# Spin-field attention layer, then latent causal attention and routed experts

A Trainium2 kernel in raw Bass, and a series of changes to it. Each change is traced through the code, then its result is given.

The first layer works over 16 blocks of 128 tokens: TensorE makes scores, the Vector engine finds row maxima, ScalarE exponentiates, and the resulting field passes through a tanh into `th`, which Pool adds to `X` in place (`X1 = X`) before two normalisations into `Y` and `YR`. The second layer is causal attention with 16 heads over a latent key, followed by a routed expert layer. `plan_layers` writes one list of steps, and TensorE, ScalarE, Vector and Pool each follow it in the same order, after a short list `early` that TensorE, ScalarE and Pool thread into the first layer's loop. The engines are ordered by counting semaphores alone. PSUM scratch turns are numbered in `turn`: TensorE raises `filled` once per turn, and the reader named in `EMPTIES` (`gate` stands for ScalarE's `gc` copy) raises its own count when it has read the bank.

## The inputs

The reference program's inputs, by name, type and shape:

~~~text
L0_attn_x: float32 [1, 2048, 128]
L0_attn_W_spin: float32 [128, 128]
L0_attn_b_spin: float32 [128]
L0_attn_W_global: float32 [128, 128]
L0_attn_W_J: float32 [128, 128]
L0_attn_beta: float32 [1]
L0_ffn_w_ln1: float32 [128]
L0_ffn_Wq: float32 [128, 1024]
L0_ffn_Wkva: float32 [128, 48]
L0_ffn_Wkvb: float32 [16, 512]
L0_ffn_Wo: float32 [1024, 128]
L0_ffn_w_ln2: float32 [128]
L0_ffn_Wgate: float32 [128, 8]
L0_ffn_expert_bias: float32 [8]
L0_ffn_Wg: float32 [8, 128, 64]
L0_ffn_Wu: float32 [8, 128, 64]
L0_ffn_Wd: float32 [8, 64, 128]
L0_ffn_sWg: float32 [1, 128, 64]
L0_ffn_sWu: float32 [1, 128, 64]
L0_ffn_sWd: float32 [1, 64, 128]
~~~

## The kernel

This version passes the check below. Parts that the changes do not touch are left out, as marked.

~~~python
from contextlib import ExitStack
import concourse.bass as bass
from concourse import mybir
from concourse.alu_op_type import AluOpType as ALU
F32 = mybir.dt.float32
F32R = mybir.dt.float32r
U32 = mybir.dt.uint32
ACT = mybir.ActivationFunctionType
AX = mybir.AxisListType
P = 128
N = 2048
NB = N // P
GB = 4
NG = NB // GB
BANK = 512
H = 16
HG = 4
LAT = 16
ROPE = 32
NOPE = 32
KD = LAT + ROPE
VW = 32
EXPERT_BLOCKS = ((0, 4), (4, 4), (8, 4), (12, 3), (15, 1))
E = 8
EI = 64
EPS = 1e-5
BIG = 1e30
SCALE_A = 1.0 / float(P) ** 0.5
SCALE_B = 0.125
SLOTS = 16
AV_LAG = 3
Y_LAG = 2
PREP = 50
X_LAG = 8
ROW_LAG = 2
NM_LEAD = 6
ST_BANKS = (0, 1)
MX_BANKS = (2, 4, 5)
SB, MB = len(ST_BANKS), len(MX_BANKS)
def key_blocks(i):
    return [i] + list(range(i))
EARLY = 8
EMPTIES = {"lt": "dve", "xr": "act", "qp": "act", "tq": "act", "tk": "act", "nm": "act", "yt": "dve", "yn": "act", "yo": "dve",
           "hx": "act", "lg": "dve", "eg": "gate", "eu": "dve", "ec": "dve", "ed": "dve"}
def plan_layers():
    def project(i):
        return [("xr", i), ("qp", i, 0), ("qp", i, 1)]
    def stack(i):
        return [("tk", i)] + [("tq", i, g) for g in range(4)]
    def maxima(i):
        return [("mx", i, h, c) for h in range(H) for c in range(i // 4 + 1)]
    def experts(t):
        steps = [("hx", t), ("lg", t), ("eg", t, 0), ("lx", t), ("eu", t, 0), ("ra", t), ("rb", t), ("rt", t), ("eg", t, 1), ("eu", t, 1)]
        steps += [("eg", t, 2), ("eu", t, 2), ("ec", t, 0), ("eg", t, 3), ("eu", t, 3), ("ec", t, 1), ("eg", t, 4), ("eu", t, 4)]
        return steps + [("ec", t, 2), ("ec", t, 3), ("ed", t)]
    early = {}
    for n, steps in ((10, project(0)), (11, project(1) + stack(0)), (12, project(2) + stack(1)), (13, project(3) + stack(2))):
        for m, step in enumerate(steps):
            early[n, m] = step
    first, second = maxima(0), maxima(1)
    plan = []
    for n in range(NB // 2):
        plan += [("lf", n)] + first[2 * n:2 * n + 2]
    plan.append(("nr", 0))
    for n in range(NB // 2):
        plan += [("lf", NB // 2 + n)] + second[2 * n:2 * n + 2]
        if n == 1:
            plan.append(("nm", 0))
    plan += [("nr", 1), ("st", 0, 0, 0), ("nm", 1)]
    late = []
    slot = 0
    side = []
    for i in range(NB):
        tiles = [(g, j) for j in key_blocks(i) for g in range(4)]
        count = len(tiles)
        y_lag = min(Y_LAG, i + 1)
        by = max(1, count - NM_LEAD, count * 6 // 10)
        maxi = maxima(i + 1) if 1 <= i < NB - 1 else []
        if i < 2:
            maxi = maxima(2)[:H // 2] if i == 0 else maxima(2)[H // 2:]
        prep = (stack(i + 2) if 1 <= i < NB - 2 else []) + (project(i + 3) if 1 <= i < NB - 3 else [])
        prep_by = max(1, count * PREP // 100)
        starts = [first for first, _ in EXPERT_BLOCKS]
        if i in starts[1:]:
            t, start = starts.index(i) - 1, slot + AV_LAG + 4 * Y_LAG + X_LAG
            end = slot + 4 * sum(range(i + 1, i + 1 + EXPERT_BLOCKS[t + 1][1])) - 4
            steps = experts(t)
            side = [(start + (end - start) * n // len(steps), step) for n, step in enumerate(steps)]
        for n, (g, j) in enumerate(tiles):
            if slot > 0:
                plan.append(("st", i, g, j))
            if g == 3:
                wait = AV_LAG + (4 if j == i and i > 0 else 0)
                late.append((slot + wait, len(late), ("av", i, j)))
            if n == count - 1:
                for m, kind in enumerate(("yt", "yn", "yo")):
                    late.append((slot + AV_LAG + (m + 1) * y_lag, 99, (kind, i)))
            plan += [x[2] for x in sorted(late) if x[0] <= slot]
            late = [x for x in late if x[0] > slot]
            plan += maxi[min(n, by) * len(maxi) // by:min(n + 1, by) * len(maxi) // by]
            if n + 1 == by and maxi and i > 0:
                plan.append(("nr", i + 1))
            if n + 1 == min(by + ROW_LAG, count) and maxi and i > 0:
                plan.append(("nm", i + 1))
            plan += prep[min(n, prep_by) * len(prep) // prep_by:min(n + 1, prep_by) * len(prep) // prep_by]
            plan += [step for at, step in side if at == slot]
            if i == 0 and n == 1:
                plan += [("lt",), ("lh",)]
            if i == 8 and n == 24:
                plan.append(("ln",))
            if i == 8 and n == 31:
                plan.append(("ly",))
            slot += 1
    plan += [x[2] for x in sorted(late)] + experts(len(EXPERT_BLOCKS) - 1)
    spaced, gate, turns = [], None, 0
    for step in plan:
        turns += step[0] in EMPTIES
        if gate and (turns == 2 or step == ("eu",) + gate):
            spaced.append(("gc",) + gate)
            gate = None
        spaced.append(step)
        if gate and step[0] == "st":
            spaced.append(("gc",) + gate)
            gate = None
        if step[0] == "eg":
            gate, turns = step[1:], 0
    return early, spaced
def build(nc, x, w_spin, b_spin, w_global, w_j, beta, w_ln1, w_ln2, w_nope, w_all, w_kv, w_out,
          w_gate, e_bias, w_eg, w_eu, w_ed, w_sd, ident, future, iota, cos, sin, out):
    early, plan = plan_layers()
    turn, emptied, tally = {}, [], {"act": 0, "dve": 0, "gate": 0}
    all_steps = [early[at] for at in sorted(early)] + plan
    max_no, tile_no, av_no = {}, {}, {}
    for step in all_steps:
        if step[0] in EMPTIES:
            who = EMPTIES[step[0]]
            tally[who] += 1
            turn[step] = len(emptied)
            emptied.append((who, tally[who]))
        elif step[0] == "mx":
            max_no[step] = len(max_no)
# ... lines 142 to 146 left out
    for _, i, j in av_no:
        av_order.setdefault(i, []).append(j)
    tile_keys = {n: key for key, n in tile_no.items()}
    def av_count(n):
        i, _, j = tile_keys[n]
        return av_no["av", i, j] + 1
    def chunk(i, c):
        k0, k1 = c * BANK, min((c + 1) * BANK, (i + 1) * P)
        return k0, k1, (i * P - k0 if k1 == (i + 1) * P else k1 - k0)
    ctx = ExitStack()
    with ctx:
        def sb(name, shape, dt=F32):
            return ctx.enter_context(nc.sbuf_tensor(name, shape, dt))
        def sem(name):
            return ctx.enter_context(nc.semaphore(name))
        psum = ctx.enter_context(nc.psum_tensor("psum", [P, 8, BANK], F32))
# ... lines 163 to 180 left out
        X = sb("X", [P, NB, P]); X1 = X; Y = sb("Y", [P, NB, P]); YR = sb("YR", [P, NB, P])
# ... lines 182 to 196 left out
        def take(count):
            nonlocal used
            used += count
            return region[:, used - count:used]
# ... lines 201 to 269 left out
        def tokens(t):
            return slice(t * BANK, (t + 1) * BANK)
        def group(t):
            return slice(t * GB, (t + 1) * GB)
        def expert_tokens(t):
            first, count = EXPERT_BLOCKS[t]
            return slice(first * P, (first + count) * P)
        def expert_blocks(t):
            first, count = EXPERT_BLOCKS[t]
            return slice(first, first + count)
        def bank4(b):
            return psum[:, b, :].rearrange("p (a c) -> p a c", a=GB)
        def misc(T):
            return psum[:, 7 if T < len(early) else 6 + (T - len(early)) % 2, :]
        def turn_before(T):
            E0 = len(early)
            return T - 1 if 0 < T < E0 else T - 2 if T >= E0 + 2 else None
        def wait_emptied(eng, T):
            who, count = emptied[T]
            eng.wait_ge({"act": act_emptied, "dve": dve_emptied, "gate": gate_copied}[who], count)
        HALVES = ((0, 1 + H // 2), (1 + H // 2, 1 + H))
        ROUTE_STEPS = 12
        @block.sync
        def _(sp):
            for t in range(NG):
                sp.dma_start(X[:, group(t), :], x_view[:, group(t), :]).then_inc(x_in[t], 16)
                if t == 0:
                    sp.dma_start(idn[:], ident).then_inc(idn_in, 16)
# ... lines 298 to 314 left out
        def _(pe):
            def transpose(dst, src):
                rows = src.shape[0]
                return nc.tensor.transpose(dst, src, idn[0:rows, 0:rows])
# ... lines 319 to 332 left out
            def spins_by_tokens(t):
                pe.wait_ge(s_ready, t + 1)
                if t < 2:
                    pe.wait_ge(xnT_ready, NG)
                else:
                    pe.wait_ge(st_ready, t - 1)
                for u in range(GB):
                    last = transpose(psum[:, 4 + t % 2, u * P:(u + 1) * P], sT[:, (GB * t + u) * P:(GB * t + u + 1) * P])
                last.then_inc(st_filled, 1)
            def absorb():
                pe.wait_ge(w2_in, W2)
                pe.wait_ge(kv_placed, 16)
                for k in range(4):
                    last = nc.tensor.matmul(psum[:, 6, k * 64:(k + 1) * 64], wnope[:, k, :], kv_diag[:, k, :], start=True, stop=True)
                last.then_inc(absorb_filled, 1)
                for k in range(4):
                    c = BANK // 2 + (k // 2) * P
                    last = nc.tensor.matmul(psum[64 * (k % 2):64 * (k % 2) + 64, 6, c:c + P], kv_diag[:, k, :],
                                            wout[:, k, :], start=True, stop=True)
                last.then_inc(absorb_filled, 1)
            def global_field():
                pe.wait_ge(mean_step, 3)
                pe.wait_ge(absorb_ready, 2)
                nc.tensor.matmul(psum[:, 6, 0:P], mean_b[:], wgl[:], start=True, stop=True).then_inc(gi_filled, 1)
            def energy(t):
                pe.wait_ge(s_ready, NG)
                if t >= 1:
                    pe.wait_ge(e_ready, t)
                nc.tensor.matmul(psum[:, 7, :], wj[:], sT[:, tokens(t)], start=True, stop=True).then_inc(e_filled, 1)
            def probs_transposed(n, k):
                pe.wait_ge(exp_done, 2 * n + 1 + k // 2)
                if 4 * n + k >= 2:
                    pe.wait_ge(pT_ready, 4 * n + k - 1)
                for m in range(4):
                    last = transpose(psum[:, 4 + k % 2, m * P:(m + 1) * P], prob[:, n % 2, (4 * k + m) * P:(4 * k + m + 1) * P])
                last.then_inc(pT_filled, 1)
            def local_field(t, m0, m1):
                pe.wait_ge(pT_ready, 16 * (t + 1))
                if t == 0 and m0 == 0:
                    pe.wait_ge(gi_ready, 1)
                if 1 <= t < NG - 1 and m0 == 0:
                    pe.wait_ge(z_ready, GB * t)
                for m in range(m0, m1):
                    last = nc.tensor.matmul(psum[:, 6 if t < NG - 1 else 3, :], s_tok[:, m, :], probT[:, t % 2, m, :],
                                            start=(m == 0), stop=(m == NB - 1))
                if m1 == NB:
                    last.then_inc(o_filled, 1)
            def local_field_by_tokens(t, dst):
                pe.wait_ge(oT_ready, t + 1)
                for u in range(GB):
                    last = transpose(dst[:, u * P:(u + 1) * P], oT[:, u * P:(u + 1) * P])
                last.then_inc(ot_filled if t < NG - 1 else filled, 1)
            def follow(step):
                kind, i = step[0], step[1] if len(step) > 1 else None
                T = turn.get(step)
                if T is not None and turn_before(T) is not None:
                    wait_emptied(pe, turn_before(T))
                if kind == "lf":
# ... lines 391 to 425 left out
                elif kind == "st":
                    _, _, g, j = step
                    n = tile_no[i, g, j]
                    if g == 0 and j == i:
                        pe.wait_ge(max_row_in, 16 * (i + 1))
                    if n >= SB:
# ... lines 432 to 437 left out
                elif kind == "av":
                    j = step[2]
                    first, final = j == av_order[i][0], j == av_order[i][-1]
                    if first:
                        pe.wait_ge(acc_emptied, i) if i >= 1 else pe.wait_ge(oT_ready, NG)
                    pe.wait_ge(tile_exp, tile_no[i, 3, j] + 1)
                    if j == i:
# ... lines 445 to 476 left out
                elif kind in ("eg", "eu"):
                    k, width = step[2], EXPERT_BLOCKS[i][1] * P
                    rows, es = (P, slice(2 * k, 2 * k + 2)) if k < 4 else (EI, slice(E, E + 1))
                    nc.tensor.matmul(misc(T)[0:rows, 0:width], (weg if kind == "eg" else weu)[:, es, :], xfT[:, expert_tokens(i)],
                                     start=True, stop=True).then_inc(filled, 1)
                elif kind == "ec":
# ... lines 483 to 487 left out
                elif kind == "ed":
                    wait_emptied(pe, turn["ec", i, 3])
                    pe.wait_ge(sd_half, 2)
                    for u in range(EXPERT_BLOCKS[i][1]):
                        for k in range(5):
                            rows = P if k < 4 else EI
                            last = nc.tensor.matmul(misc(T)[:, u * P:(u + 1) * P], hT[0:rows, k, u * P:(u + 1) * P],
                                                    wed[:, k, :] if k < 4 else wsd[:], start=(k == 0), stop=(k == 4))
                    last.then_inc(filled, 1)
            energy(0)
            spins_by_tokens(0)
            spins_by_tokens(1)
            for t in range(NG):
                for u in range(GB):
# ... lines 502 to 509 left out
                    if n == 0:
                        spins_by_tokens(2)
                        spins_by_tokens(3)
                        absorb()
                        pe.wait_ge(st_ready, NG)
                        pe.wait_ge(idr_ready, 1)
                    if n == 1:
                        global_field()
                    if u == 1 and t < NG - 1:
                        energy(t + 1)
                    if t >= 2 and u == 0:
                        local_field_by_tokens(t - 2, psum[:, 6, :])
                    for m in range(EARLY):
                        if m < 4 and n >= 1:
                            probs_transposed(n - 1, m)
                        if m >= 4 and t >= 1:
                            local_field(t - 1, 4 * u + m - 4, 4 * u + m - 3)
                        if (n, m) in early:
                            pe.wait_ge(e_ready, NG)
                            follow(early[n, m])
            for k in range(4):
                probs_transposed(NB - 1, k)
                if k == 1:
                    local_field_by_tokens(NG - 2, psum[:, 6, :])
            pe.wait_ge(exp_done, 2 * NB)
            pe.wait_ge(pT_ready, 4 * NB)
            pe.wait_ge(oT_ready, NG - 1)
            pe.wait_ge(z_ready, GB * (NG - 1))
            pe.wait_ge(const_set, 3)
            pe.wait_ge(k_one_set, 1)
            for step in plan:
                follow(step)
        @block.scalar
        def _(act):
# ... lines 544 to 551 left out
            def absorb():
                act.wait_ge(w2_in, W2)
                act.wait_ge(absorb_filled, 2)
                nc.scalar.copy(wall[:, 1:H + 1, 0:LAT], psum[:, 6, 0:H * LAT].rearrange("p (h r) -> p h r", h=H)).then_inc(absorb_ready, 1)
                nc.scalar.copy(wvo[:], psum[:, 6, BANK // 2:BANK].rearrange("p (k c) -> p k c", k=2)).then_inc(absorb_ready, 1)
            def energy(t):
                act.wait_ge(e_filled, t + 1)
                nc.scalar.mul(eT[:, t % 2, :], psum[:, 7, :], SCALE_A).then_inc(e_ready, 1)
            def probs_transposed(n, k):
                t, u = n // GB, n % GB
                if u == 0 and k == 0 and t >= 2:
                    act.wait_ge(o_filled, t - 1)
                act.wait_ge(pT_filled, 4 * n + k + 1)
                nc.scalar.copy(probT[:, t % 2, 4 * k:4 * k + 4, u * P:(u + 1) * P], bank4(4 + k % 2)).then_inc(pT_ready, 1)
            def field_tanh(t):
                wait_emptied(act, turn["lt",]) if t == NG - 1 else act.wait_ge(z_ready, GB * (t + 1))
                if t >= 1:
                    act.wait_ge(x1_ready, t)
                nc.scalar.activation(th[:], z[:], ACT.Tanh, scale=bet[:]).then_inc(th_ready, 1)
            def follow(step):
                kind, i = step[0], step[1] if len(step) > 1 else None
                T = turn.get(step)
                if T is not None and emptied[T][0] in ("act", "gate"):
                    act.wait_ge(filled, T + 1)
                if kind == "lh":
                    field_tanh(NG - 1)
                elif kind == "xr":
                    nc.scalar.activation(xrT[:, i % 2, :], misc(T)[:, 0:P], ACT.Copy, scale=ln1[:]).then_inc(act_emptied, 1)
                elif kind == "qp":
                    h0, h1 = HALVES[step[2]]
                    if i >= 1:
                        act.wait_ge(q_high, 4 * (i - 1) + 2 * step[2] + 2)
                    nc.scalar.copy(raw[:, h0:h1, :], misc(T)[:, 0:(h1 - h0) * KD].rearrange("p (h d) -> p h d", d=KD)).then_inc(act_emptied, 1)
                elif kind == "tk":
                    nc.scalar.copy(kT[0:2 * KD, 0, i * P:(i + 1) * P], misc(T)[0:2 * KD, 0:P])
                    nc.scalar.copy(kT[0:2 * KD, 1, i * P:(i + 1) * P], misc(T)[0:2 * KD, P:2 * P]).then_inc(act_emptied, 1)
                elif kind == "tq":
                    g = step[2]
                    nc.scalar.copy(qT[0:2 * KD, i % 3, g * BANK:(g + 1) * BANK], misc(T)[0:2 * KD, :]).then_inc(act_emptied, 1)
                elif kind == "nm":
                    if i >= 1:
                        act.wait_ge(max_row_in, 16 * i)
                    nc.scalar.copy(neg_maxT[:, :], misc(T)[0:H, 0:P]).then_inc(act_emptied, 1)
                elif kind == "st":
                    n = tile_no[step[1:]]
                    act.wait_ge(tile_filled, n + 1)
                    if n >= SLOTS:
                        act.wait_ge(av_done, av_count(n - SLOTS))
                    nc.scalar.activation(pb[:, n % SLOTS, :], psum[:, ST_BANKS[n % SB], :], ACT.Exp, scale=SCALE_B).then_inc(tile_exp, 1)
                elif kind == "av" and step[2] == av_order[i][-1]:
                    act.wait_ge(av_done, av_no[step] + 1)
                    if i >= 1:
                        act.wait_ge(filled, turn["yt", i - 1] + 1)
                    nc.scalar.copy(acc_s, psum[:, 3, :]).then_inc(acc_emptied, 1)
                elif kind == "yn":
                    nc.scalar.copy(yT[:], misc(T)[:, 0:2 * P].rearrange("p (k c) -> p k c", k=2)).then_inc(act_emptied, 1)
                elif kind == "hx":
                    nc.scalar.activation(xfT[:, expert_tokens(i)], misc(T)[:, 0:EXPERT_BLOCKS[i][1] * P], ACT.Copy, scale=ln2[:]).then_inc(act_emptied, 1)
                elif kind == "lx":
                    g = expert_blocks(i)
                    act.wait_ge(route, ROUTE_STEPS * i + 2)
                    nc.scalar.activation(pe_[:, g, :], lshift[:, g, :], ACT.Exp).then_inc(lexp_ready, 1)
                elif kind == "eg":
                    rows, width = P if step[2] < 4 else EI, EXPERT_BLOCKS[i][1] * P
                    if 5 * i + step[2] >= 1:
                        act.wait_ge(ga_done, 5 * i + step[2])
                    nc.scalar.activation(tg[0:rows, 0:width], misc(T)[0:rows, 0:width], ACT.Tanh, scale=0.5)
                elif kind == "gc":
                    rows, width = P if step[2] < 4 else EI, EXPERT_BLOCKS[i][1] * P
                    nc.scalar.copy(gs[0:rows, 0:width], misc(turn["eg", i, step[2]])[0:rows, 0:width]).then_inc(gate_copied, 1)
            energy(0)
            for t in range(NG):
                act.wait_ge(st_filled, t + 1)
                nc.scalar.copy(s_tok[:, group(t), :], bank4(4 + t % 2)).then_inc(st_ready, 1)
            for t in range(NG):
                for u in range(GB):
                    n = GB * t + u
                    if u == 1 and t < NG - 1:
                        energy(t + 1)
                    for m in range(4):
                        if n >= 1:
                            probs_transposed(n - 1, m)
                        if (n, m) in early:
                            follow(early[n, m])
                    act.wait_ge(bias_ready, n + 1)
                    for half in range(2):
                        nc.scalar.activation(prob[:, n % 2, half * N // 2:(half + 1) * N // 2], psum[:, 2 * half:2 * half + 2, :], ACT.Exp,
                                             bias=nbias[:, n:n + 1], accum_out=rsum2[:, n, half:half + 1]).then_inc(exp_done, 1)
                    for m in range(4, EARLY):
                        if (n, m) in early:
                            follow(early[n, m])
                    if n == 0:
                        absorb()
                    if t >= 2 and u == 0:
                        field_tanh(t - 2)
            for k in range(4):
                probs_transposed(NB - 1, k)
            field_tanh(NG - 2)
            for step in plan:
                follow(step)
        @block.vector
        def _(dve):
# ... lines 654 to 677 left out
            def mean_of_s():
                dve.wait_ge(s_ready, NG)
                nc.vector.tensor_reduce(mean_sum[:], mean_parts[:], AX.X, ALU.add).then_inc(mean_step, 1)
                dve.wait_ge(mean_step, 1)
                nc.vector.tensor_scalar(mean_sum[:], mean_sum[:], 1.0 / N, None, ALU.mult).then_inc(mean_step, 1)
                dve.wait_ge(mean_step, 2)
                nc.vector.tensor_copy(mean_b[:], mean_sum[:].to_broadcast([P, P])).then_inc(mean_step, 1)
            def field_sums(t):
                dve.wait_ge(o_filled, t + 1)
                if t >= 1:
                    dve.wait_ge(ot_filled, t)
                nc.vector.tensor_copy(oT, psum[:, 6 if t < NG - 1 else 3, :]).then_inc(oT_ready, 1)
            def field(t, by_tokens):
                dve.wait_ge(exp_done, 2 * GB * (t + 1))
                nc.vector.tensor_reduce(rsum[:, group(t)], rsum2[:, group(t), :], AX.X, ALU.add).then_inc(rden_ready, 1)
                dve.wait_ge(rden_ready, 2 * t + 1)
                nc.vector.reciprocal(rden[:, group(t)], rsum[:, group(t)]).then_inc(rden_ready, 1)
                dve.wait_ge(rden_ready, 2 * t + 2)
                dve.wait_ge(sg_ready, NG)
                if t >= 1:
                    dve.wait_ge(th_ready, t)
                for u in range(GB):
                    b = GB * t + u
                    last = nc.vector.scalar_tensor_tensor(z[:, u * P:(u + 1) * P], by_tokens[:, u * P:(u + 1) * P], rden[:, b:b + 1],
                                                          sg[:, b, :], ALU.mult, ALU.add)
                    if t < NG - 1 or u < GB - 1:
                        last.then_inc(z_ready, 1)
                return last
            def norm1(t):
                dve.wait_ge(x1_ready, t + 1)
                for b in range(GB * t, GB * t + GB):
                    nc.vector.bn_stats(stats1[:, b, :], X1[:, b, :]).then_inc(y_stats, 1)
                for b in range(GB * t, GB * t + GB):
                    dve.wait_ge(y_stats, b + 1)
                    nc.vector.bn_aggr(mom1[:, b, :], stats1[:, b, :]).then_inc(y_mom, 1)
            def norm1_out(t):
                dve.wait_ge(y_pool, 5 * t + 2)
                dve.wait_ge(y_mom, GB * (t + 1))
                for b in range(GB * t, GB * t + GB):
                    nc.vector.tensor_scalar(Y[:, b, :], X1[:, b, :], mom1[:, b, 0:1], rs1[:, b:b + 1], ALU.subtract, ALU.mult).then_inc(y_ready, 1)
            for n in range(NB):
                t, u = n // GB, n % GB
                for half in range(2):
                    dve.wait_ge(sc_filled, 2 * n + half + 1)
                    nc.vector.tensor_reduce(hmax[:, n, half:half + 1], psum[:, 2 * half:2 * half + 2, :], AX.XY, ALU.max).then_inc(max_found, 1)
                dve.wait_ge(max_found, 2 * n + 2)
                nc.vector.tensor_scalar(nbias[:, n:n + 1], hmax[:, n, 0:1], hmax[:, n, 1:2], -1.0, ALU.max, ALU.mult).then_inc(bias_ready, 1)
                if n == 0:
                    mean_of_s()
                if n == 1:
                    dve.wait_ge(gi_filled, 1)
                    nc.vector.tensor_copy(gi[:], psum[:, 6, 0:P]).then_inc(gi_ready, 1)
                if t >= 1 and u == 3:
                    field_sums(t - 1)
                if t >= 2 and u == 0:
                    dve.wait_ge(ot_filled, t - 1)
                    field(t - 2, psum[:, 6, :])
                if t >= 2 and u == 1:
                    norm1(t - 2)
                    norm1_out(t - 2)
            dve.wait_ge(ot_filled, NG - 1)
            field(NG - 2, psum[:, 6, :])
            norm1(NG - 2)
            norm1_out(NG - 2)
            route_steps = []
            def route_step(ins):
                ins.then_inc(route, 1)
                route_steps.append(ins)
                dve.wait_ge(route, len(route_steps))
            mask_marks = []
            for step in plan:
                kind, i = step[0], step[1] if len(step) > 1 else None
                T = turn.get(step)
                if kind == "lf" and i == NB - 1:
                    field_sums(NG - 1)
                elif kind == "lt":
                    dve.wait_ge(filled, T + 1)
                    field(NG - 1, misc(T)).then_inc(dve_emptied, 1)
                elif kind == "ln":
                    norm1(NG - 1)
                elif kind == "ly":
                    norm1_out(NG - 1)
                elif kind == "mx":
                    _, _, h, c = step
                    m = max_no[step]
                    k0, k1, diag = chunk(i, c)
                    dve.wait_ge(max_filled, m + 1)
                    if i >= 2:
                        dve.wait_ge(neg_max_ready, i - 1)
                    scores = psum[:, MX_BANKS[m % MB], :]
                    if diag > 0:
                        last = nc.vector.tensor_reduce(part_max[:, i % 2, h, c:c + 1], scores[:, 0:diag], AX.X, ALU.max)
                    if diag < k1 - k0:
                        if len(mask_marks) >= 2:
                            dve.wait_ge(max_emptied, mask_marks[-2])
                        spot = c + 1 if diag > 0 else c
                        last = nc.vector.tensor_tensor_reduce(out=masked[len(mask_marks) % 2][:], in0=scores[:, diag:k1 - k0], in1=fut[:], scale=1.0, scalar=-BIG,
                                                              op0=ALU.add, op1=ALU.max, accum_out=part_max[:, i % 2, h, spot:spot + 1])
                        mask_marks.append(m + 1)
                    last.then_inc(max_emptied, 1)
                elif kind == "nr":
                    spots = i // 4 + (2 if i % 4 else 1)
                    dve.wait_ge(max_emptied, max_no["mx", i, H - 1, i // 4] + 1)
                    if i >= 1:
                        dve.wait_ge(filled, turn["nm", i - 1] + 1)
                    nc.vector.tensor_reduce(neg_max[:, :], part_max[:, i % 2, :, 0:spots], AX.X, ALU.max, negate=True).then_inc(neg_max_ready, 1)
                elif kind == "yt":
                    src = misc(T)[:, :].rearrange("p (m g d) -> p m g d", m=HG, g=4)
# ... lines 786 to 800 left out
                elif kind == "lg":
# ... lines 802 to 805 left out
                    wait_emptied(dve, T)
                    route_step(nc.vector.tensor_reduce(lmax[:, g], logit[:, g, :], AX.X, ALU.max))
                    route_step(nc.vector.tensor_tensor(lshift[:, g, :], logit[:, g, :], lmax[:, g].unsqueeze(2).to_broadcast([P, count, E]), ALU.subtract))
                elif kind in ("ra", "rb", "rt"):
                    g, (first, count) = expert_blocks(i), EXPERT_BLOCKS[i]
                    iota_b = iot[:].unsqueeze(1).to_broadcast([P, count, E])
                if kind == "ra":
                    dve.wait_ge(lexp_ready, i + 1)
                    for b in range(first, first + count):
                        last = nc.vector.max(top[:, b, :], pe_[:, b, :])
                    route_step(last)
                    for b in range(first, first + count):
# ... lines 818 to 830 left out
                elif kind == "eu":
                    k, width = step[2], EXPERT_BLOCKS[i][1] * P
                    rows = P if k < 4 else EI
                    wait_emptied(dve, turn["eg", i, k])
                    if 5 * i + k >= 1:
# ... lines 836 to 838 left out
                    dve.wait_ge(filled, T + 1)
                    if i >= 1 and k == 0:
                        dve.wait_ge(filled, turn["ed", i - 1] + 1)
                    nc.vector.tensor_tensor(hT[0:rows, k, 0:width], ga[0:rows, 0:width], misc(T)[0:rows, 0:width], ALU.mult).then_inc(dve_emptied, 1)
# ... lines 843 to 857 left out
        def _(pool):
            nc.gpsimd.memset(half_neg[:], -0.5).then_inc(const_set, 1)
            nc.gpsimd.memset(val[:], 0.0).then_inc(const_set, 1)
            pool.wait_ge(const_set, 2)
            nc.gpsimd.memset(val[:, :, LAT:LAT + 1], 1.0).then_inc(const_set, 1)
            nc.gpsimd.memset(kv_diag[:], 0.0).then_inc(kv_zero, 1)
            for t in range(NG):
                g = group(t)
                pool.wait_ge(x_mom, GB * (t + 1))
                nc.gpsimd.tensor_scalar(var_e[:, g], mom[:, g, 1], EPS, None, ALU.add).then_inc(x_var, 1)
                pool.wait_ge(x_var, t + 1)
                nc.gpsimd.tensor_tensor(rstd[:, g], var_e[:, g], half_neg[:, g], ALU.pow).then_inc(x_rstd, 1)
            pool.wait_ge(gi_ready, 1)
            for t in range(NG):
                nc.gpsimd.tensor_tensor(sg[:, group(t), :], s_tok[:, group(t), :], gi[:].unsqueeze(1).to_broadcast([P, GB, P]), ALU.add).then_inc(sg_ready, 1)
            def norm1(t):
                g = group(t)
                pool.wait_ge(th_ready, t + 1)
                nc.gpsimd.tensor_tensor(X1[:, g, :], X[:, g, :], th[:].rearrange("p (b c) -> p b c", b=GB), ALU.add).then_inc(x1_ready, 1)
                pool.wait_ge(y_mom, GB * (t + 1))
                nc.gpsimd.tensor_scalar(ve1[:, g], mom1[:, g, 1], EPS, None, ALU.add).then_inc(y_pool, 1)
                pool.wait_ge(y_pool, 5 * t + 1)
                nc.gpsimd.tensor_tensor(rs1[:, g], ve1[:, g], half_neg[:, 0:GB], ALU.pow).then_inc(y_pool, 1)
                pool.wait_ge(y_pool, 5 * t + 2)
                nc.gpsimd.tensor_tensor(sq1[:, g], rs1[:, g], rs1[:, g], ALU.mult).then_inc(y_pool, 1)
                pool.wait_ge(y_pool, 5 * t + 3)
                nc.gpsimd.tensor_tensor(ms1[:, g], sq1[:, g], mom1[:, g, 1], ALU.mult).then_inc(y_pool, 1)
                pool.wait_ge(y_pool, 5 * t + 4)
                nc.gpsimd.tensor_scalar(me1[:, g], ms1[:, g], EPS, None, ALU.add).then_inc(y_pool, 1)
                pool.wait_ge(y_pool, 5 * t + 5)
                nc.gpsimd.tensor_tensor(rr1[:, g], me1[:, g], half_neg[:, 0:GB], ALU.pow).then_inc(y_rms, 1)
                pool.wait_ge(y_rms, t + 1)
                pool.wait_ge(y_ready, GB * (t + 1))
                for b in range(GB * t, GB * t + GB):
                    nc.gpsimd.tensor_scalar(YR[:, b, :], Y[:, b, :], rr1[:, b:b + 1], None, ALU.mult).then_inc(yr_ready, 1)
            def follow(step):
                kind, i = step[0], step[1] if len(step) > 1 else None
                if kind == "ln":
                    norm1(NG - 1)
                elif kind == "qp":
                    mid = LAT + ROPE // 2
                    h0, h1 = HALVES[step[2]]
                    done = 2 * i + step[2]
                    part, turned = raw[:, h0:h1, :], rot[:, h0:h1, :]
                    high, low = qs[:, h0:h1, 0, :], qs[:, h0:h1, 1, :]
                    table = lambda values: values.to_broadcast([P, h1 - h0, values.shape[2]])
                    wait_emptied(pool, turn[step])
                    if i >= 1:
                        pool.wait_ge(filled, turn["tq", i - 1, 2 * step[2] + 1] + 1)
                    nc.gpsimd.tensor_tensor(turned[:, :, 0:ROPE // 2], part[:, :, mid:KD], table(sn[:, i:i + 1, 0:ROPE // 2]), ALU.mult).then_inc(rotated, 1)
                    nc.gpsimd.tensor_tensor(turned[:, :, ROPE // 2:ROPE], part[:, :, LAT:mid], table(sn[:, i:i + 1, ROPE // 2:ROPE]), ALU.mult).then_inc(rotated, 1)
                    pool.wait_ge(rotated, 4 * done + 2)
                    nc.gpsimd.tensor_tensor(part[:, :, LAT:KD], part[:, :, LAT:KD], table(cs[:, i:i + 1, :]), ALU.mult).then_inc(rotated, 1)
                    pool.wait_ge(rotated, 4 * done + 3)
                    nc.gpsimd.tensor_tensor(part[:, :, LAT:KD], part[:, :, LAT:KD], turned, ALU.add).then_inc(rotated, 1)
                    pool.wait_ge(rotated, 4 * done + 4)
                    nc.gpsimd.tensor_scalar(high, part, 1.0, None, ALU.mult).then_inc(q_high, 1)
                    pool.wait_ge(q_high, 2 * done + 1)
                    if h0 == 0:
                        nc.gpsimd.tensor_copy(val[:, i, 0:LAT], part[:, 0, 0:LAT])
                    nc.gpsimd.tensor_tensor(low, part, high.bitcast(F32), ALU.subtract).then_inc(q_high, 1)
                    pool.wait_ge(q_high, 2 * done + 2)
                    if h0 == 0:
                        nc.gpsimd.tensor_scalar(ks[:, :, 0, :], qs[:, 0, :, :].bitcast(F32), 1.0, None, ALU.mult)
                        nc.gpsimd.tensor_scalar(ks[:, :, 1, :], qs[:, 0, :, :].bitcast(F32), 1.0, None, ALU.mult).then_inc(q_split, 1)
                elif kind == "st" and step[3] == i:
                    g = step[2]
                    n = tile_no[i, g, i]
                    pool.wait_ge(tile_exp, n + 1)
                    tile = pb[:, n % SLOTS, :].rearrange("p (h q) -> p h q", h=HG)
                    nc.gpsimd.affine_select(out=tile, in_=tile, compare_op=ALU.is_ge, fill=0.0, base=0,
                                            pattern=[[0, HG], [1, P]], channel_multiplier=-1).then_inc(tile_masked, 1)
                elif kind == "yo" and i + 1 in [first + count for first, count in EXPERT_BLOCKS]:
                    t = [first + count for first, count in EXPERT_BLOCKS].index(i + 1)
                    g = expert_blocks(t)
                    pool.wait_ge(h_mom, i + 1)
                    nc.gpsimd.tensor_tensor(ms2[:, g], mom2[:, g, 0], mom2[:, g, 0], ALU.mult).then_inc(h_pool, 1)
                    pool.wait_ge(h_pool, 4 * t + 1)
                    nc.gpsimd.tensor_tensor(ms2[:, g], ms2[:, g], mom2[:, g, 1], ALU.add).then_inc(h_pool, 1)
                    pool.wait_ge(h_pool, 4 * t + 2)
                    nc.gpsimd.tensor_scalar(ms2[:, g], ms2[:, g], EPS, None, ALU.add).then_inc(h_pool, 1)
                    pool.wait_ge(h_pool, 4 * t + 3)
                    nc.gpsimd.tensor_tensor(r2[:, g], ms2[:, g], half_neg[:, g], ALU.pow).then_inc(h_pool, 1)
                    pool.wait_ge(h_pool, 4 * t + 4)
                    for b in range(EXPERT_BLOCKS[t][0], i + 1):
                        nc.gpsimd.tensor_scalar(xn2[:, b, :], hid[:, b, :], r2[:, b:b + 1], None, ALU.mult).then_inc(xn2_ready, 1)
                    nc.gpsimd.tensor_tensor(x1h[:, g, :], X1[:, g, :], hid[:, g, :], ALU.add).then_inc(x1h_ready, 1)
                elif kind == "rt":
                    g, count = expert_blocks(i), EXPERT_BLOCKS[i][1]
                    pool.wait_ge(route, ROUTE_STEPS * (i + 1))
                    if i >= 1:
                        pool.wait_ge(filled, turn["ec", i - 1, 3] + 1)
                    wide = comb_b[:, 0:count, :].rearrange("p b (e n) -> p (b e) n", e=E)
                    narrow = comb[:, g, :].rearrange("p b e -> p (b e)").unsqueeze(2).to_broadcast([P, count * E, EI])
                    nc.gpsimd.tensor_copy(wide, narrow).then_inc(comb_ready, 1)
            for n in range(2 * GB, NB):
                if n % GB == 1:
                    norm1(n // GB - 2)
                for m in range(EARLY):
                    if (n, m) in early:
                        follow(early[n, m])
            norm1(NG - 2)
            for step in plan:
                follow(step)
_OUT = [((1, 2048, 128), "float32")]
def kernel(**inputs):
    import numpy as _np
    import concourse.bacc as _bacc
    from concourse import mybir as _mybir
    from concourse.bass_utils import run_bass_kernel_spmd as _run
    a = {k: _np.asarray(v) for k, v in inputs.items()}
    wq = a["L0_ffn_Wq"].reshape(P, H, 64)
    wkva = a["L0_ffn_Wkva"]
    pairs_first = _np.concatenate([_np.arange(0, ROPE, 2), _np.arange(1, ROPE, 2)])
    w_all = _np.zeros((P, H + 1, KD), _np.float32)
    w_all[:, 1:, LAT:] = wq[:, :, NOPE + pairs_first]
    w_all[:, 0, :LAT] = wkva[:, :LAT]
# ... lines 975 to 1001 left out
    for name, v in arrays.items():
        v = _np.ascontiguousarray(v)
        maps[f"in_{name}"] = v
        args.append(nc.dram_tensor(f"in_{name}", v.shape, _mybir.dt.from_np(v.dtype), kind="ExternalInput").ap())
    args.append(nc.dram_tensor("out_0", (N, P), _mybir.dt.float32, kind="ExternalOutput").ap())
# ... lines 1007 to 1010 left out
~~~

## The check

Each version is built for the chip and then run in the instruction-level simulator with its race detector on. The run must end, and the outputs must be finite and agree with the reference within bounds. A version can fail by a data race (a PSUM bank conflict among them), a semaphore race, a deadlock, NaN or inf, wrong values, a read of memory that it has not written, or a refusal by the build. The simulator fills memory that was never written with NaN and refuses most reads of bytes that still belong to an earlier tile.

## Change 1, to the kernel above

This one passes the check and is taken as given; a later change starts from it.

~~~diff
--- before.py
+++ after.py
@@ -522,7 +522,7 @@
                     for m in range(EARLY):
                         if m < 4 and n >= 1:
                             probs_transposed(n - 1, m)
-                        if m >= 4 and t >= 1:
+                        if 4 <= m < 8 and t >= 1:
                             local_field(t - 1, 4 * u + m - 4, 4 * u + m - 3)
                         if (n, m) in early:
                             pe.wait_ge(e_ready, NG)
~~~

## Change 2, to the kernel above

~~~diff
--- before.py
+++ after.py
@@ -74,7 +74,7 @@
         tiles = [(g, j) for j in key_blocks(i) for g in range(4)]
         count = len(tiles)
         y_lag = min(Y_LAG, i + 1)
-        by = max(1, count - NM_LEAD, count * 6 // 10)
+        by = max(count - NM_LEAD, count * 4 // 10) if i > 0 else count
         maxi = maxima(i + 1) if 1 <= i < NB - 1 else []
         if i < 2:
             maxi = maxima(2)[:H // 2] if i == 0 else maxima(2)[H // 2:]
~~~

The change recomputes `by`, the number of tile slots over which a block's `mx` steps are spread, with a separate value for block 0. Two things are to be checked: whether every `mx` step of a block precedes its `nr` and `nm` steps and these precede the block's first `st`, and whether the moved `nm` turns leave each `misc` bank emptied before its next fill.

`count` is 4(i + 1), so `by` becomes 4, 3 and 6 for blocks 0, 1 and 2; from block 3 on, `count - NM_LEAD` is the largest term in both formulas. Block 0 emits two of the first eight `maxima(2)` steps in each of its four slots. Block 1 emits the other eight in slots 0 to 2, `("nr", 2)` in slot 2 and `("nm", 2)` in slot 4 of eight. Block 2 ends `maxima(3)` and has its `nr` in slot 5, its `nm` in slot 7 of twelve. Within a slot `maxi` is appended before `nr` and `nm`, so both precede the next block's first `st`. The `mx` steps keep their mutual order, hence `max_no` and their banks.

`("nm", 2)` now falls between `("yn", 0)` in slot 4 and `("yo", 0)` in slot 5. `turn` and `emptied` are counted from this plan, and a fill T waits for turn T - 2, the previous user of its bank: `nm` waits for `("qp", 4, 1)`, `yo` for `yn`. Block 2 gives the same neighbours, with `("qp", 5, 1)`. TensorE matmuls complete in program order (the Trainium skill's TensorE page), so `filled` counts match.

Verdict: it passes the check.

Result: the version passed the check.

## Change 3, on top of change 1

This one passes the check and is taken as given; later changes start from it.

~~~diff
--- before.py
+++ after.py
@@ -39,7 +39,8 @@
 SB, MB = len(ST_BANKS), len(MX_BANKS)
 def key_blocks(i):
     return [i] + list(range(i))
-EARLY = 8
+EARLY = 9
+NORM_AT = {(3, 3): [("ln", 2)], (3, 7): [("ly", 2)], (8, 24): [("ln", 3)], (8, 31): [("ly", 3)]}
 EMPTIES = {"lt": "dve", "xr": "act", "qp": "act", "tq": "act", "tk": "act", "nm": "act", "yt": "dve", "yn": "act", "yo": "dve",
            "hx": "act", "lg": "dve", "eg": "gate", "eu": "dve", "ec": "dve", "ed": "dve"}
 def plan_layers():
@@ -74,7 +75,7 @@
         tiles = [(g, j) for j in key_blocks(i) for g in range(4)]
         count = len(tiles)
         y_lag = min(Y_LAG, i + 1)
-        by = max(1, count - NM_LEAD, count * 6 // 10)
+        by = max(count - NM_LEAD, count * 4 // 10) if i > 0 else count
         maxi = maxima(i + 1) if 1 <= i < NB - 1 else []
         if i < 2:
             maxi = maxima(2)[:H // 2] if i == 0 else maxima(2)[H // 2:]
@@ -106,10 +107,7 @@
             plan += [step for at, step in side if at == slot]
             if i == 0 and n == 1:
                 plan += [("lt",), ("lh",)]
-            if i == 8 and n == 24:
-                plan.append(("ln",))
-            if i == 8 and n == 31:
-                plan.append(("ly",))
+            plan += NORM_AT.get((i, n), [])
             slot += 1
     plan += [x[2] for x in sorted(late)] + experts(len(EXPERT_BLOCKS) - 1)
     spaced, gate, turns = [], None, 0
@@ -737,8 +735,6 @@
                     norm1_out(t - 2)
             dve.wait_ge(ot_filled, NG - 1)
             field(NG - 2, psum[:, 6, :])
-            norm1(NG - 2)
-            norm1_out(NG - 2)
             route_steps = []
             def route_step(ins):
                 ins.then_inc(route, 1)
@@ -754,9 +750,9 @@
                     dve.wait_ge(filled, T + 1)
                     field(NG - 1, misc(T)).then_inc(dve_emptied, 1)
                 elif kind == "ln":
-                    norm1(NG - 1)
+                    norm1(i)
                 elif kind == "ly":
-                    norm1_out(NG - 1)
+                    norm1_out(i)
                 elif kind == "mx":
                     _, _, h, c = step
                     m = max_no[step]
@@ -870,10 +866,12 @@
             pool.wait_ge(gi_ready, 1)
             for t in range(NG):
                 nc.gpsimd.tensor_tensor(sg[:, group(t), :], s_tok[:, group(t), :], gi[:].unsqueeze(1).to_broadcast([P, GB, P]), ALU.add).then_inc(sg_ready, 1)
-            def norm1(t):
+            def residual1(t):
                 g = group(t)
                 pool.wait_ge(th_ready, t + 1)
                 nc.gpsimd.tensor_tensor(X1[:, g, :], X[:, g, :], th[:].rearrange("p (b c) -> p b c", b=GB), ALU.add).then_inc(x1_ready, 1)
+            def norm1(t):
+                g = group(t)
                 pool.wait_ge(y_mom, GB * (t + 1))
                 nc.gpsimd.tensor_scalar(ve1[:, g], mom1[:, g, 1], EPS, None, ALU.add).then_inc(y_pool, 1)
                 pool.wait_ge(y_pool, 5 * t + 1)
@@ -892,8 +890,10 @@
                     nc.gpsimd.tensor_scalar(YR[:, b, :], Y[:, b, :], rr1[:, b:b + 1], None, ALU.mult).then_inc(yr_ready, 1)
             def follow(step):
                 kind, i = step[0], step[1] if len(step) > 1 else None
-                if kind == "ln":
-                    norm1(NG - 1)
+                if kind == "lh":
+                    residual1(NG - 1)
+                elif kind == "ln":
+                    norm1(i)
                 elif kind == "qp":
                     mid = LAT + ROPE // 2
                     h0, h1 = HALVES[step[2]]
@@ -952,11 +952,12 @@
                     nc.gpsimd.tensor_copy(wide, narrow).then_inc(comb_ready, 1)
             for n in range(2 * GB, NB):
                 if n % GB == 1:
+                    residual1(n // GB - 2)
                     norm1(n // GB - 2)
                 for m in range(EARLY):
                     if (n, m) in early:
                         follow(early[n, m])
-            norm1(NG - 2)
+            residual1(NG - 2)
             for step in plan:
                 follow(step)
 _OUT = [((1, 2048, 128), "float32")]
~~~

## Change 4, on top of change 3

~~~diff
--- before.py
+++ after.py
@@ -55,9 +55,11 @@
         steps += [("eg", t, 2), ("eu", t, 2), ("ec", t, 0), ("eg", t, 3), ("eu", t, 3), ("ec", t, 1), ("eg", t, 4), ("eu", t, 4)]
         return steps + [("ec", t, 2), ("ec", t, 3), ("ed", t)]
     early = {}
-    for n, steps in ((10, project(0)), (11, project(1) + stack(0)), (12, project(2) + stack(1)), (13, project(3) + stack(2))):
-        for m, step in enumerate(steps):
-            early[n, m] = step
+    for i in range(4):
+        for m, step in enumerate(project(i)):
+            early[i + 10, m] = step
+        for m, step in enumerate(stack(i) if i < 3 else []):
+            early[i + 11, m + 4] = step
     first, second = maxima(0), maxima(1)
     plan = []
     for n in range(NB // 2):
@@ -866,12 +868,10 @@
             pool.wait_ge(gi_ready, 1)
             for t in range(NG):
                 nc.gpsimd.tensor_tensor(sg[:, group(t), :], s_tok[:, group(t), :], gi[:].unsqueeze(1).to_broadcast([P, GB, P]), ALU.add).then_inc(sg_ready, 1)
-            def residual1(t):
+            def norm1(t):
                 g = group(t)
                 pool.wait_ge(th_ready, t + 1)
                 nc.gpsimd.tensor_tensor(X1[:, g, :], X[:, g, :], th[:].rearrange("p (b c) -> p b c", b=GB), ALU.add).then_inc(x1_ready, 1)
-            def norm1(t):
-                g = group(t)
                 pool.wait_ge(y_mom, GB * (t + 1))
                 nc.gpsimd.tensor_scalar(ve1[:, g], mom1[:, g, 1], EPS, None, ALU.add).then_inc(y_pool, 1)
                 pool.wait_ge(y_pool, 5 * t + 1)
@@ -890,9 +890,7 @@
                     nc.gpsimd.tensor_scalar(YR[:, b, :], Y[:, b, :], rr1[:, b:b + 1], None, ALU.mult).then_inc(yr_ready, 1)
             def follow(step):
                 kind, i = step[0], step[1] if len(step) > 1 else None
-                if kind == "lh":
-                    residual1(NG - 1)
-                elif kind == "ln":
+                if kind == "ln":
                     norm1(i)
                 elif kind == "qp":
                     mid = LAT + ROPE // 2
@@ -952,12 +950,10 @@
                     nc.gpsimd.tensor_copy(wide, narrow).then_inc(comb_ready, 1)
             for n in range(2 * GB, NB):
                 if n % GB == 1:
-                    residual1(n // GB - 2)
                     norm1(n // GB - 2)
                 for m in range(EARLY):
                     if (n, m) in early:
                         follow(early[n, m])
-            residual1(NG - 2)
             for step in plan:
                 follow(step)
 _OUT = [((1, 2048, 128), "float32")]
~~~

The change places the early `stack` steps at `m + 4` and merges `residual1` back into the Pool's `norm1`, which the plan calls at `ln` for groups 2 and 3. Two things are to be checked: whether all engines follow the `early` steps in the order of `turn`, and whether `x1_ready` reaches the count `field_tanh(NG - 1)` awaits without needing later ScalarE work.

`project(i)` gets keys (i + 10, 0 to 2) and `stack(i)` keys (i + 11, 4 to 8), 27 in all, and `EARLY` is 9. TensorE and Pool walk `n` and then `m` from 0 to 8; ScalarE walks 0 to 3, then 4 to 8 behind its exponentials. That is the order of `sorted(early)` on all three, so `turn` agrees.

`x1_ready` is raised by the add inside Pool's `norm1`. The loop gives it at `n` = 9 and 13, so it stands at 2 when Pool starts the plan; the add for group 2 waits for `("ln", 2)` in slot (3, 3). The plan holds `("st", 0, 0, 0)`, `("st", 0, 1, 0)`, then `lt` and `lh` in block 0's slot 1, then `("st", 0, 2, 0)`.

ScalarE exponentiates two tiles and at `lh` enters `field_tanh(NG - 1)`, which asks for `x1_ready` 3. Pool masks two tiles and at `("st", 0, 2, 0)` asks for `tile_exp` 3. That third exponential is queued on ScalarE behind `lh`, while the third add is queued on Pool behind this mask. Both queues are strict FIFO, as the Trainium skill's PSUM page states, so the circle closes.

Verdict: it deadlocks.

Result: the version deadlocked.

~~~text
DeadlockException: Deadlock detected!
simulate(): machine quiescent with 27 timeline(s) still parked — deadlock:
  core 0 I-1132: parked on DeviceAcquire { device: Engine { engine: PE, component: WAIT_STAGE }, role: OTHER, parts: DeviceParts { mask: 65535, mode: 0 } }
  core 0 I-1132: parked on SemWait { wait: SyncWait { sync_type: semaphore, id: 158, ant_name: Some("tile_exp"), wait_mode: sem_ge_imm, wait_value: Some(3), wait_reg: None }, receive_overhead_ns: 29 }
  core 0 I-1133: parked on DeviceAcquire { device: Engine { engine: PE, component: WAIT_STAGE }, role: OTHER, parts: DeviceParts { mask: 65535, mode: 0 } }
  core 0 I-1135: parked on DeviceAcquire { device: Engine { engine: PE, component: WAIT_STAGE }, role: OTHER, parts: DeviceParts { mask: 65535, mode: 0 } }
[cut]
~~~

## Change 5, on top of change 3

~~~diff
--- before.py
+++ after.py
@@ -55,9 +55,11 @@
         steps += [("eg", t, 2), ("eu", t, 2), ("ec", t, 0), ("eg", t, 3), ("eu", t, 3), ("ec", t, 1), ("eg", t, 4), ("eu", t, 4)]
         return steps + [("ec", t, 2), ("ec", t, 3), ("ed", t)]
     early = {}
-    for n, steps in ((10, project(0)), (11, project(1) + stack(0)), (12, project(2) + stack(1)), (13, project(3) + stack(2))):
-        for m, step in enumerate(steps):
-            early[n, m] = step
+    for i in range(4):
+        for m, step in enumerate(project(i)):
+            early[i + 10, m] = step
+        for m, step in enumerate(stack(i) if i < 3 else []):
+            early[i + 11, m + 4] = step
     first, second = maxima(0), maxima(1)
     plan = []
     for n in range(NB // 2):
~~~

The change rebuilds `early` so that each block's `project` steps start at `m` 0 and its `stack` steps, one `n` later, occupy `m` 4 to 8. Two things are to be checked: whether TensorE, ScalarE and Pool all reach every key in `early` in the order that `turn` numbers, and whether ScalarE's `tk` and `tq` copies, now behind the `prob` exponentials, leave no circular wait with TensorE.

`project(i)` takes keys (i + 10, 0 to 2) and `stack(i)`, for i below 3, keys (i + 11, 4 to 8), 27 in all. `turn` numbers them by `sorted(early)`. TensorE and Pool run `m` through `range(EARLY)`, 0 to 8, inside each `n`; ScalarE runs 0 to 3, its exponentials, then `range(4, EARLY)`. Each visits all keys by `n` and then `m`. At `m` = 8 TensorE has only the early step, since `local_field` needs `m` below 8.

An early fill waits for the turn before it. At (11, 4) `tk` waits for `("qp", 1, 1)`, copied at ScalarE's `m` = 2, ahead of the exponentials. At (11, 5) TensorE waits for the copy of (11, 4), behind them. The version it starts from has this same wait at (11, 5), with `tq` at (11, 4), so the exponentials of `n` already need nothing from TensorE after that place.

Pool's `("qp", 1, 1)` waits for the fill at (11, 8), which needs ScalarE's copy of (11, 7). ScalarE asks for that Pool result, `q_high` 8, only at (12, 2). Blocks 2 and 3 repeat these positions one and two `n` later, so no circle forms.

Verdict: it passes the check.

Result: the version passed the check.
